# A change to a kernel

A Trainium2 kernel in raw Bass for eight cores. Each change is traced through the code before it is run; then its result is given, and at the end why.

## The inputs

From the reference program:

~~~python
kernel_name = 'mk_flamingo_gated_d2_seqx_r8_c17f87'
~~~

The reference program's inputs, by name, type and shape, before any split over the cores:

~~~text
x: float32 [8, 256, 128]
ctx_1024: float32 [8, 256, 128]
g_xattn: float32 [2]
g_ffn: float32 [2]
L0_ffn_weight: float8_e4m3fn [128, 128]
L0_ffn_weight_scale: float32 []
L0_ffn_bias: float32 [128]
L1_xattn_wq: float32 [128, 128]
L1_xattn_wk: float32 [128, 128]
L1_xattn_wv: float32 [128, 128]
L1_xattn_wo: float32 [128, 128]
L1_xattn_rel_bias: float32 [32, 16]
L1_ffn_wg: float32 [128, 8]
L1_ffn_w1: float32 [8, 128, 128]
L1_ffn_w3: float32 [8, 128, 128]
~~~

## The kernel

This version passes the check below. Parts that the changes do not touch are left out, as marked.

~~~python
import math
from contextlib import ExitStack
import numpy as np
import concourse.bass as bass
from concourse import mybir
CORES = 8
S, D, H = 256, 128, 16
DH = D // H
P = 128
NT = S // P
NE = 8
EPS = 1e-5
NBUCKETS, MAXDIST = 32, 128
FP8_MAX = 448.0
NEG = -1.0e30
HG = 4
NG = H // HG
NP = H // 2
SLOTS = 8
ROWS = SLOTS * DH
Q_HIGH, Q_MID, Q_LOW = slice(0, 3), slice(3, 6, 2), slice(4, 5)
K_HIGH, K_MID, K_LOW = slice(2, 5), slice(1, 6, 4), slice(0, 1)
MAX_SLOT = 6
UNITS0 = 3 * NG
PIECES = 4
W = NT * S - P
DVE_HEADS = (2, 5, 8, 10, 12, 14, 15)
def on_diagonal(n):
    return n % 3 == 0
def unit_heads(n):
    g, k = divmod(n, 3)
    return range(HG * g, HG * g + HG) if k == 0 else range(HG * g + 2 * (k - 1), HG * g + 2 * k)
def last_unit(p):
    return 3 * (p // 2) + 1 + p % 2
def order_of_layer0():
    at = {("table turn",): -9.0, ("table",): -8.5, ("distances",): 0.2, ("write",): 0.25, ("k1",): -4.8, ("k1 out",): -4.7}
    for i in range(PIECES):
        at["K", i] = -8.0 + 0.1 * i
        at["Q", i] = (-5.0, -4.9, 0.5, 3.2)[i]
        at["Q out", i] = (-4.95, 0.5, 2.1, 6.2)[i]
        for k in range(2):
            at["K out", i, k] = (-7.0 + k, -4.9 + 0.05 * k, 0.3 + 0.1 * k, 6.5 + 1.0 * k)[i]
    at["q high", 0], at["q high", 1], at["gates",] = -7.05, -6.4, 2.6
    at["k1 high",], at["v0",], at["k1 rest",], at["k1 middle",], at["k1 low",] = 8.2, 7.0, 12.1, 12.3, 12.6
    for n in range(UNITS0):
        at["first", n] = n
    for p in range(NP):
        at["max", p] = max(last_unit(p) + 3.05, 1.5 * p + 4.05)
        at["stack", p] = at["max", p] - 0.55
        for h in (2 * p, 2 * p + 1):
            at["second", h] = at["max", p] + min(1.05 + 0.5 * p, 2.05) + 0.75 * (h % 2)
            at["mask", h] = at["second", h] + 0.5
    for g in range(NG):
        for kb in range(NT):
            at["values", g, kb] = at["second", HG * g + HG - 1] + LAG[g] + 0.5 * kb
        at["out", g] = at["values", g, 1] + 0.6
    for g in range(NG):
        at["turn", g] = at["second", H - 1] + 0.3 + 0.01 * g if g < EARLY else at["values", NG - 1, 1] + 0.3 + 0.01 * g
    at["heads", 0], at["heads", 1] = at["out", NG - 1] - 0.01, at["out", NG - 1] + 0.5
    for i in range(PIECES):
        at["K1", i] = (17.36, 17.37, 19.1, 19.11)[i]
        for k in range(2):
            at["K1 out", i, k] = 18.4 + 0.1 * i + 0.05 * k
    for i in range(DECODE_STEPS):
        at["decode", i] = UNITS0 + 0.5 * i
    return sorted(at, key=at.get)
def order_of_layer1():
    at = {}
    for i in range(PIECES):
# ... lines 70 to 86 left out
    return sorted(at, key=at.get)
DECODE_STEPS = 9
EARLY = 2
LAG = (4.2, 3.2, 2.2, 1.2)
WARM = 12
PB = 3
DVE_STACKS = (range(NP), ())
DVE_Q = ((0, 1, 3), (0,))
ORDER0, ORDER1 = order_of_layer0(), order_of_layer1()
TOTAL = dict(
    ldx=16, ldn=16, ldt=16, ldrel=16, ldonehot=16, ldgates=32, ldw8=48, ldwk=16, ldwv=16, ldwq=16, ldwo=16,
    ldwg=16, ldw1=16, ldw3=16, distw=16, table=16 * NG, outw=16 * NT,
    rmax=1, tabT=1, tabTt=1, tab=1, distp=1, dist=1, tg=1, half=1, blank=5, filled=10, ident=6, blank1=2, masked=1, warm=1, decode=DECODE_STEPS,
    stats0=5, stats1=5, stats2=5, stats3=5, rstd0=1, rstd1=1, rstd2=1, rstd3=1, xn0=2, d1=2, center=1, wc=6, wcc=7,
    q0hi=2, q0dup=2, q0parts=4, q0low=2, k0hi=1, k0dup=1, k0parts=1, k0mid=1, k0low=1,
    q1hi=2, q1dup=2, q1parts=4, q1low=2, k1hi=1, k1rest=1, k1mid=1, k1low=1,
    K0t=4, K0a=6, K0v=2, Q0t=4, Q0a=1, Q0v=3, K1t=4, K1s=8, Q1t=4, Q1a=3, Q1v=1,
    s0=UNITS0, max0=UNITS0, B0t=NP, B0v=NP, st0=H, exp0=H, pm0=H, av0=NG, ocv0=NG, oT0=NG,
    s1=H, max1=H, B1t=NP, B1a=NP, st1=H, exp1=H, pmp1=H - len(DVE_HEADS), pmv1=len(DVE_HEADS), av1=NG, oc1=2, ocv1=2, oT1=NG,
    v0c=1, k1p=1, k1c=1, v1p=1, v1c=1, rd0=4, at0=4, x1=2, x1b=2, b8g=1,
    scale=5, xsw=1, fp8=8, qz=2, qzT=2, qzc=2, ff=2, x2=2, x2T=2, x2c=2, q1p=2, qs=1, qsa=1,
    rd1=4, at1=4, atT=2, atc=1, atv=1, wo=2, x3=2, x3T=2, x3c=1, x3v=1, lg=1, lgs=1, nm1=1, by_rs=4, above=2, ties=1, rank=1, gexp=2, gk=1,
    gsum=3, h1=4, h3=4, th=4, sil=4, ev=5, dga=8, mix=5, acc=1, part=2, y=2,
)
def gated_two_layer_kernel(nc, x, ctx_n, ctx_t, g_x, g_f, w8, w8s, b8, wq, wk, wv, wo, rel, wg, w1, w3,
                           onehot, out):
    f32, bf16, i32, u8 = mybir.dt.float32, mybir.dt.bfloat16, mybir.dt.int32, mybir.dt.uint8
    ALU, ACT, AX = mybir.AluOpType, mybir.ActivationFunctionType, mybir.AxisListType
    SCALE = 1.0 / math.sqrt(DH)
    dist_d = nc.dram_tensor("bias_by_distance", [H, 2 * S], f32).ap()
    with ExitStack() as ctx:
        def sb(name, shape, dt=f32):
            return ctx.enter_context(nc.sbuf_tensor(name, shape, dt))
        def pb(name):
            return ctx.enter_context(nc.psum_tensor(name, [P, 512], f32))
        sems = {n: ctx.enter_context(nc.semaphore(n)) for n in TOTAL}
        idf, idb = sb("idf", [P, P]), sb("idb", [P, P], bf16)
        causal = sb("causal", [P, HG, P], bf16)
        minus_half, before = sb("minus_half", [P, NT]), sb("before", [P, NE, NE])
# ... lines 126 to 129 left out
        g_s, tg, half = sb("g_s", [P, 4]), sb("tg", [P, 4]), sb("half", [P, 1])
        i1, i2, i3 = (sb(f"code{i}", [D, D], i32) for i in range(3))
        fa, fb, fc = (sb(f"field{i}", [D, D]) for i in range(3))
        relT, rmax, tabT, tab = sb("relT", [H, NBUCKETS]), sb("rmax", [H, 1]), sb("tabT", [H, NBUCKETS]), sb("tab", [NBUCKETS, H])
        onehot_s, dist = sb("onehot_s", [NBUCKETS, 2 * S]), sb("dist", [H, 2 * S])
# ... lines 135 to 140 left out
        d1, center = sb("d1", [P, NT, D]), sb("center", [P, P])
        x1, x1b, x2, x3, b8g = sb("x1", [P, NT, D]), sb("x1b", [P, NT, D]), sb("x2", [P, NT, D]), sb("x3", [P, NT, D]), sb("b8g", [P, D])
        qx, kx = ([sb(f"{n}x{i}", [P, NT * H, SLOTS, DH], bf16) for i in range(2)] for n in "qk")
        rq, rk = ([sb(f"r{n}{i}", [P, NT * H, DH]) for i in range(2)] for n in "qk")
        k1f = sb("k1f", [P, NT, D])
        qA, qB = ([sb(f"{n}{i}", [P, NP, S], bf16) for i in range(2)] for n in ("qA", "qB"))
        kS = [sb(f"kS{i}", [P, H, S], bf16) for i in range(2)]
        vals = [sb(f"vals{i}", [P, NT, H, DH + 1]) for i in range(2)]
        probs = [sb("probs0", [P, PB, HG, S + P]), sb("probs1", [P, PB, HG, NT * S])]
        o = [sb(f"o{i}", [P, NG, S]) for i in range(2)]
        rd, at = [sb(f"rd{i}", [P, NT, H]) for i in range(2)], [sb(f"at{i}", [P, NT, D]) for i in range(2)]
        amax, xs, inv, xsw = (sb(n, [P, NT]) for n in ("amax", "xs", "inv", "xsw"))
        yq, mg, qz = sb("yq", [P, NT, D]), sb("mg", [P, NT, D]), sb("qz", [P, NT, D], bf16)
# ... lines 154 to 160 left out
        pS, pE, pO, pX = ([pb(f"p{n}{i}") for i in range(2)] for n in "SEOX")
        half_bf = {id(t): t[:, :].bitcast(bf16) for t in pS + pE + pO + pX}
        pS.append(pX[1])
        scratch, blank = sb("scratch", [P, NT]), sb("blank", [P, 512], bf16)
        block = ctx.enter_context(nc.Block())
        def by_head(t):
            return t[:, :, :].rearrange("p c (h e) -> p (c h) e", e=DH)
        def slots(t, which):
            return t[:, :, which, :]
        HALF = NT * H // 2
        def query_row(c, h):
            return h // (H // 2) * HALF + c * (H // 2) + h % (H // 2)
        def key_row(c, h):
            return c * H + h
        def half_of(t, i):
            return t[:, :, i * D // 2:(i + 1) * D // 2].rearrange("p c (h e) -> p c h e", e=DH)
        def half_slots(t, i, which):
            return t[:, i * HALF:(i + 1) * HALF, which, :]
        def out_copied(layer, g):
            if layer == 0:
                return "ocv0", g + 1
            return ("oc1", g + 1) if g < 2 else ("ocv1", g - 1)
        def repeated(t, n):
            return t.unsqueeze(2).to_broadcast([P, t.shape[1], n, DH])
        def piece(t, i):
            return t[:, 2 * i:2 * i + 2, :].rearrange("p a s -> p (a s)")
        def queries_bank(layer, i):
            return (((pS[0], ("S", 0)), (pX[0], "X0"), (pE[0], ("E", 0)), (pO[0], ("O", 0))),
                    ((pE[0], ("E", 0)), (pE[1], ("E", 1)), (pX[0], "X0"), (pE[0], ("E", 0))))[layer][i]
        def keys_bank(i):
            return ((pE[0], ("E", 0)), (pE[1], ("E", 1)), (pO[0], ("O", 0)), (pO[1], ("O", 1)))[i]
        def queries_copied(layer, i):
            by_dve = i in DVE_Q[layer]
            return f"Q{layer}v" if by_dve else f"Q{layer}a", sum((j in DVE_Q[layer]) == by_dve for j in range(i + 1))
        def keys_copied(i):
            return "K0v" if i == 1 else "K0a", (2, 2, 4, 6)[i]
        def maxima_copied(layer, p):
            by_dve = p in DVE_STACKS[layer]
            return f"B{layer}v" if by_dve else f"B{layer}a", sum((j in DVE_STACKS[layer]) == by_dve for j in range(p + 1))
        def product_banks(t):
            return ((pX[0], "X0"), (pX[1], "X1")) if t == 2 else ((pS[t % 2], ("S", t % 2)), (pE[t % 2], ("E", t % 2))) if t < 2 else \
                ((pS[0], ("S", 0)), (pE[0], ("E", 0)))
        def queries_turned(layer, i):
            return half_bf[id(queries_bank(layer, i)[0])][:, 0:2 * S]
        def keys_turned(bank, k):
            return half_bf[id(bank)][rows_of(k), 0:2 * S].rearrange("p (a s) -> p a s", a=2)
        def rows_of(k):
            return slice(ROWS * k, ROWS * (k + 1))
        def key_piece(layer, i, k):
            return kS[layer][rows_of(k), 4 * i + k:4 * i + 4:2, :]
        def other_rows(layer, k):
            return kS[layer][rows_of(1 - k), k::2, :].bitcast(f32)
        def bias_of(h):
            a = ebias[:, h, 0:S]
            return bass.AP(a.tensor, a.offset, [a.ap[0], [P, NT], [1, S]])
        @block.sync
        def _(sp):
            def load(dst, src, sem):
                sp.dma_start(dst, src).then_inc(sems[sem], 16)
            load(x_s[:, :, :], x.rearrange("(c p) d -> p c d", p=P), "ldx")
            load(relT[:, :], rel, "ldrel")
# ... lines 222 to 235 left out
            sp.wait_ge(sems["dist"], TOTAL["dist"])
# ... lines 237 to 246 left out
        def _(act):
            def copy(dst, src, sem):
                nc.scalar.activation(dst, src, ACT.Copy).then_inc(sems[sem], 1)
            act.dma_start(ctxn[:, :, :], ctx_n.rearrange("(c p) d -> p c d", p=P)).then_inc(sems["ldn"], 16)
            act.wait_ge(sems["filled"], 1)
            nc.scalar.activation(scratch[:, :], minus_half[:, :], ACT.Exp).then_inc(sems["warm"], 1)
            def exponentials(layer, h):
                g, j = divmod(h, HG)
                if j == 0 and g >= PB:
                    act.wait_ge(sems[f"av{layer}"], g - PB + 1)
                act.wait_ge(sems[f"st{layer}"], h + 1)
                n = NT * S if layer else S + P
                nc.scalar.activation(probs[layer][:, g % PB, j, :], pE[h % 2][:, 0:n], ACT.Exp,
                                     scale=1.0 if layer else SCALE).then_inc(sems[f"exp{layer}"], 1)
            def query_copies(layer, i):
                act.wait_ge(sems[f"q{layer}hi"], i + 1)
                copy(half_slots(qx[layer], i, slice(1, 3)), repeated(half_slots(qx[layer], i, 0), 2), f"q{layer}dup")
            def common(layer, item):
                kind, i = item[0], item[1] if len(item) > 1 else None
                if kind == "Q out" and i not in DVE_Q[layer]:
                    act.wait_ge(sems[f"Q{layer}t"], i + 1)
                    copy(piece(qA[layer], i), queries_turned(layer, i), f"Q{layer}a")
                elif kind == "stack" and i not in DVE_STACKS[layer]:
                    act.wait_ge(sems[f"B{layer}t"], i + 1)
                    copy(qB[layer][:, i, :], half_bf[id(pX[0])][:, 0:S], f"B{layer}a")
                elif kind == "second":
                    exponentials(layer, i)
                elif kind == "out" and layer and i < 2:
                    act.wait_ge(sems[f"av{layer}"], i + 1)
                    copy(o[layer][:, i, :], pO[i % 2][:, 0:S], f"oc{layer}")
# ... lines 277 to 279 left out
            copy(slots(kx[0], K_MID), repeated(rk[0][:, :, :], 2), "k0mid")
            act.wait_ge(sems["rmax"], TOTAL["rmax"])
            nc.scalar.activation(tabT[:, :], relT[:, :], ACT.Exp, bias=rmax[:, 0:1]).then_inc(sems["tabT"], 1)
            for item in ORDER0:
                common(0, item)
                if item[0] == "K out" and item[1] != 1:
                    act.wait_ge(sems["K0t"], item[1] + 1)
                    copy(key_piece(0, *item[1:]), keys_turned(keys_bank(item[1])[0], item[2]), "K0a")
                elif item[0] == "q high":
                    query_copies(0, item[1])
                elif item[0] == "k1 out":
                    act.wait_ge(sems["k1p"], 1)
                    copy(k1f[:, :, :].rearrange("p c d -> p (c d)"), pS[1][:, 0:S], "k1c")
                elif item[0] == "k1 high":
# ... lines 294 to 296 left out
                elif item[0] == "gates":
                    act.wait_ge(sems["ldgates"], TOTAL["ldgates"])
                    nc.scalar.activation(tg[:, :], g_s[:, :], ACT.Tanh).then_inc(sems["tg"], 1)
                elif item[0] == "table":
                    act.wait_ge(sems["tabTt"], TOTAL["tabTt"])
                    copy(tab[:, :], pS[1][0:NBUCKETS, 0:H], "tab")
                elif item[0] == "write":
                    act.wait_ge(sems["distp"], TOTAL["distp"])
                    copy(dist[:, :], pX[1][0:H, :], "dist")
                elif item[0] == "K1 out":
                    i, k = item[1:]
                    act.wait_ge(sems["K1t"], i + 1)
                    if i == 0:
                        act.wait_ge(sems["blank1"], TOTAL["blank1"])
                    copy(key_piece(1, i, k), keys_turned((pS + pE)[i if i < 2 else i + 1], k), "K1s")
            act.wait_ge(sems["wc"], 2)
            copy(wqc[:, :], pS[0][:, 0:D], "wcc")
            copy(wgc[:, :], pS[0][:, D:D + NE], "wcc")
            for i, (w, bank) in enumerate(((w1c, pS[1]), (w1c, pE[0]), (w3c, pE[1]), (w3c, pS[0]))):
                act.wait_ge(sems["wc"], 3 + i)
                copy(w[:, i % 2 * 4 * D:(i % 2 + 1) * 4 * D], bank[:, :], "wcc")
            act.wait_ge(sems["ldwo"], TOTAL["ldwo"])
            nc.scalar.activation(wog[:, :], wo_s[:, :], ACT.Copy, scale=tg[:, 1:2]).then_inc(sems["wcc"], 1)
            act.wait_ge(sems["v1p"], 1)
            copy(vals[1][:, :, :, 0:DH], pE[0][:, 0:S].rearrange("p (c h e) -> p c h e", c=NT, h=H), "v1c")
# ... lines 322 to 328 left out
            act.wait_ge(sems["q1p"], 2)
            nc.scalar.activation(xn[2][:, 1, :], pS[1][:, 0:D], ACT.Copy, scale=rs[2][:, 1:2]).then_inc(sems["qsa"], 1)
            for i in range(2):
                query_copies(1, i)
# ... lines 333 to 338 left out
            def half_tanh(t):
                act.wait_ge(sems["h1"], t + 1)
                if t >= 2:
                    act.wait_ge(sems["sil"], t - 1)
                nc.scalar.activation(th[:, t % 2, :], product_banks(t)[0][0][:, :], ACT.Tanh, scale=rh[:, t // 2:t // 2 + 1]).then_inc(sems["th"], 1)
            def diagonals(t):
                for j in range(4):
                    e = 4 * (t % 2) + j
                    nc.scalar.activation(diag[:, t - 2, j, :], idf[:, :], ACT.Copy, scale=gk[:, 1, e:e + 1]).then_inc(sems["dga"], 1)
# ... lines 348 to 360 left out
        def _(pool):
            def fill(ins):
                ins.then_inc(sems["filled"], 1)
            fill(pool.memset(minus_half[:, :], -0.5))
            fill(pool.memset(blank[:, :], 0.0))
            for t in (idb, idf):
                pool.memset(t[:, :], 1.0).then_inc(sems["ident"], 1)
            pool.wait_ge(sems["ident"], 2)
            for t in (idb, idf):
                pool.affine_select(out=t[:, :], in_=t[:, :], compare_op=ALU.is_ge, fill=0.0, base=0,
                                   pattern=[[1, P]], channel_multiplier=-1).then_inc(sems["ident"], 1)
            pool.wait_ge(sems["ident"], 4)
            for t in (idb, idf):
                pool.affine_select(out=t[:, :], in_=t[:, :], compare_op=ALU.is_ge, fill=0.0, base=0,
                                   pattern=[[-1, P]], channel_multiplier=1).then_inc(sems["ident"], 1)
            pool.wait_ge(sems["blank"], 1)
            fill(pool.memset(kx[0][:, :, MAX_SLOT, 0:1], 1.0))
            pool.wait_ge(sems["filled"], 3)
            fill(pool.memset(other_rows(0, 1), 0.0))
            pool.wait_ge(sems["filled"], 4)
            def root(i):
                pool.wait_ge(sems[f"stats{i}"], TOTAL[f"stats{i}"])
                r = rs[i] if i < 3 else rh
                pool.tensor_tensor(r[:, :], r[:, :], minus_half[:, :], ALU.pow).then_inc(sems[f"rstd{i}"], 1)
            root(0)
            pool.wait_ge(sems["k0mid"], 1)
            pool.tensor_tensor(kx[0][:, :, K_LOW.start, :], rk[0][:, :, :], kx[0][:, :, K_MID.start, :],
                               ALU.subtract).then_inc(sems["k0low"], 1)
            fill(pool.memset(causal[:, :, :], 0.0))
            pool.wait_ge(sems["filled"], 5)
            fill(pool.affine_select(out=causal[:, :, :], in_=causal[:, :, :], compare_op=ALU.is_ge, fill=NEG, base=0,
                                    pattern=[[0, HG], [-1, P]], channel_multiplier=1))
            for t in vals:
                fill(pool.memset(t[:, :, :, DH:DH + 1], 1.0))
            pool.wait_ge(sems["blank"], 3)
            fill(pool.memset(kx[1][:, :, MAX_SLOT, 0:1], 1.0))
            fill(pool.memset(before[:, :, :], 1.0))
            pool.wait_ge(sems["filled"], TOTAL["filled"])
            pool.affine_select(out=before[:, :, :], in_=before[:, :, :], compare_op=ALU.is_gt, fill=0.0, base=0,
                               pattern=[[1, NE], [-1, NE]], channel_multiplier=0).then_inc(sems["masked"], 1)
            for ready, k in (("masked", 0), ("blank1", 1)):
                pool.wait_ge(sems[ready], 1)
                pool.memset(other_rows(1, k), 0.0).then_inc(sems["blank1"], 1)
            pool.wait_ge(sems["blank1"], TOTAL["blank1"])
            for item in ORDER0:
                if item[0] == "mask":
                    h = item[1]
                    pool.wait_ge(sems["exp0"], h + 1)
                    pu = probs[0][:, h // HG % PB, h % HG, :].rearrange("p (b t) -> p b t", t=P)[:, 0:3:2, :]
                    pool.affine_select(out=pu, in_=pu, compare_op=ALU.is_ge, fill=0.0, base=0,
                                       pattern=[[0, NT], [1, P]], channel_multiplier=-1).then_inc(sems["pm0"], 1)
            pool.tensor_scalar(center[:, :], idf[:, :], 1.0 / D, None, ALU.subtract).then_inc(sems["center"], 1)
            pool.wait_ge(sems["tg"], TOTAL["tg"])
            pool.wait_ge(sems["ldw8"], TOTAL["ldw8"])
            pool.tensor_scalar(b8g[:, :], b8_s[:, :], tg[:, 2:3], None, ALU.mult).then_inc(sems["b8g"], 1)
            root(1)
            pool.wait_ge(sems["b8g"], TOTAL["b8g"])
# ... lines 418 to 427 left out
            pool.wait_ge(sems["half"], TOTAL["half"])
# ... lines 429 to 433 left out
            pool.tensor_tensor(nmr[:, :], nm1[:, :], rs[3][:, :], ALU.mult).then_inc(sems["by_rs"], 1)
            pool.tensor_scalar(rsq[:, :], rs[3][:, :], half[:, 0:1], None, ALU.mult).then_inc(sems["by_rs"], 1)
            pool.wait_ge(sems["by_rs"], 3)
            pool.tensor_tensor(rsq[:, :], rsq[:, :], rs[3][:, :], ALU.mult).then_inc(sems["by_rs"], 1)
# ... lines 438 to 448 left out
        def _(dve):
            v = nc.vector
            def raised(ins, sem):
                ins.then_inc(sems[sem], 1)
            for t in (kx[0], qx[0], kx[1], qx[1]):
                raised(v.memset(t[:, :, MAX_SLOT:, :].rearrange("p n s e -> p n (s e)").bitcast(f32), 0.0), "blank")
            raised(v.memset(other_rows(0, 0), 0.0), "blank")
            def stats(i, src, ready):
                for c in range(NT):
                    if ready:
                        dve.wait_ge(sems[ready], c + 1)
                    v.bn_stats(bn[i][:, c, :], src[:, c, :]).then_inc(sems[f"stats{i}"], 1)
                for c in range(NT):
                    dve.wait_ge(sems[f"stats{i}"], c + 1)
                    v.bn_aggr(mv[i][:, c, :], bn[i][:, c, :]).then_inc(sems[f"stats{i}"], 1)
                dve.wait_ge(sems[f"stats{i}"], 2 * NT)
                if i < 3:
                    v.tensor_scalar(rs[i][:, :], mv[i][:, :, 1], EPS, None, ALU.add).then_inc(sems[f"stats{i}"], 1)
                else:
                    v.tensor_scalar(rh[:, :], mv[i][:, :, 1], EPS, 4.0, ALU.add, ALU.mult).then_inc(sems[f"stats{i}"], 1)
            def normalise(i, src):
                dve.wait_ge(sems[f"rstd{i}"], TOTAL[f"rstd{i}"])
                for c in range(NT):
                    v.tensor_scalar(xn[i][:, c, :], src[:, c, :], mv[i][:, c, 0:1], rs[i][:, c:c + 1],
                                    ALU.subtract, ALU.mult).then_inc(sems[f"xn{i}"], 1)
            def split_queries(layer, src):
                q, t, r = f"q{layer}", qx[layer], rq[layer]
                def slot(i, which):
                    return half_slots(t, i, which).rearrange("p (c h) e -> p c h e", c=NT)
                def rests(i):
                    return r[:, i * HALF:(i + 1) * HALF, :]
                def high(i):
                    v.tensor_copy(slot(i, 0), half_of(src, i)).then_inc(sems[q + "hi"], 1)
                def rest(i):
                    dve.wait_ge(sems[q + "hi"], i + 1)
                    v.tensor_tensor(rests(i).rearrange("p (c h) e -> p c h e", c=NT), half_of(src, i), slot(i, 0),
                                    ALU.subtract).then_inc(sems[q + "parts"], 1)
                def middle(i):
                    dve.wait_ge(sems[q + "parts"], 2 * i + 1)
                    v.tensor_copy(half_slots(t, i, Q_MID), repeated(rests(i), 2)).then_inc(sems[q + "parts"], 1)
                def low(i):
                    dve.wait_ge(sems[q + "parts"], 2 * i + 2)
                    v.tensor_tensor(half_slots(t, i, Q_LOW.start), rests(i), half_slots(t, i, Q_MID.start),
                                    ALU.subtract).then_inc(sems[q + "low"], 1)
# ... lines 493 to 507 left out
            v.tensor_reduce(rmax[:, :], relT[:, :], AX.X, ALU.max, negate=True).then_inc(sems["rmax"], 1)
# ... lines 509 to 515 left out
                    dve.wait_ge(sems["decode"], step)
# ... lines 517 to 528 left out
            def stack_piece(layer, i):
                dve.wait_ge(sems[f"Q{layer}t"], i + 1)
                v.tensor_copy(piece(qA[layer], i), queries_turned(layer, i)).then_inc(sems[f"Q{layer}v"], 1)
            def stack_maxima(layer, p):
                dve.wait_ge(sems[f"B{layer}t"], p + 1)
                v.tensor_copy(qB[layer][:, p, :], half_bf[id(pX[0])][:, 0:S]).then_inc(sems[f"B{layer}v"], 1)
            def maxima(layer, n):
                dve.wait_ge(sems[f"s{layer}"], n + 1)
                slot = qx[layer][:, :, MAX_SLOT, 0]
                if layer:
                    dst, width = slot[:, query_row(0, n):query_row(1, n) + 1:H // 2], S
                else:
                    c, hs = 0 if on_diagonal(n) else 1, unit_heads(n)
                    dst, width = slot[:, query_row(c, hs.start):query_row(c, hs.start) + len(hs)], P if on_diagonal(n) else S
                v.tensor_reduce(dst, pS[n % 3][:, :].rearrange("p (n k) -> p n k", k=width), AX.X, ALU.max,
                                negate=True).then_inc(sems[f"max{layer}"], 1)
            def out_copy(layer, g):
                dve.wait_ge(sems[f"av{layer}"], g + 1)
                v.tensor_copy(o[layer][:, g, :], pO[g % 2][:, 0:S]).then_inc(sems[f"ocv{layer}"], 1)
            def heads_out(layer, last):
                hs = slice(HG * EARLY, H) if last else slice(0, HG * EARLY)
                n = hs.stop - hs.start
                dve.wait_ge(sems[f"oT{layer}"], NG if last else EARLY)
                ot = [pX[c][:, :].rearrange("p (h r) -> p h r", h=H)[:, hs, :] for c in range(NT)]
                for c in range(NT):
                    v.reciprocal(rd[layer][:, c, hs], ot[c][:, :, DH]).then_inc(sems[f"rd{layer}"], 1)
                for c in range(NT):
                    dve.wait_ge(sems[f"rd{layer}"], c + 1 + (NT if last else 0))
                    v.tensor_tensor(at[layer][:, c, :].rearrange("p (h e) -> p h e", h=H)[:, hs, :], ot[c][:, :, 0:DH],
                                    rd[layer][:, c, hs].unsqueeze(2).to_broadcast([P, n, DH]), ALU.mult).then_inc(sems[f"at{layer}"], 1)
            for item in ORDER0:
                if item[0] == "Q out" and item[1] in DVE_Q[0]:
                    stack_piece(0, item[1])
                elif item[0] == "K out" and item[1] == 1:
                    dve.wait_ge(sems["K0t"], item[1] + 1)
                    v.tensor_copy(key_piece(0, *item[1:]), keys_turned(keys_bank(item[1])[0], item[2])).then_inc(sems["K0v"], 1)
                elif item[0] == "first":
                    maxima(0, item[1])
                elif item[0] == "stack" and item[1] in DVE_STACKS[0]:
                    stack_maxima(0, item[1])
                elif item[0] == "k1 rest":
                    dve.wait_ge(sems["k1hi"], 1)
# ... lines 571 to 584 left out
            dve.wait_ge(sems["tg"], TOTAL["tg"])
            raised(v.tensor_scalar(half[:, :], tg[:, 3:4], 0.5, None, ALU.mult), "half")
# ... lines 587 to 666 left out
            dve.wait_ge(sems["masked"], TOTAL["masked"])
# ... lines 668 to 673 left out
            def silu(t):
                dve.wait_ge(sems["th"], t + 1)
                v.scalar_tensor_tensor(out=sil[:, t % 2, :], in0=th[:, t % 2, :], scalar=1.0, in1=product_banks(t)[0][0][:, :],
                                       op0=ALU.add, op1=ALU.mult).then_inc(sems["sil"], 1)
            def experts(t, cols=slice(0, 4 * D)):
                dve.wait_ge(sems["sil"], t + 1)
                dve.wait_ge(sems["h3"], t + 1)
                v.tensor_tensor(ev[:, t, :, :].rearrange("p e d -> p (e d)")[:, cols], sil[:, t % 2, cols], product_banks(t)[1][0][:, cols],
                                ALU.mult).then_inc(sems["ev"], 1)
# ... lines 683 to 714 left out
        def _(pe):
            mm, tr = nc.tensor.matmul, nc.tensor.transpose
            read_by = {}
            def take(bank, sem=None, k=None):
                if bank in read_by:
                    reader, count = read_by[bank]
                    pe.wait_ge(sems[reader], count)
                read_by[bank] = (sem, k)
            def turn_piece(bank, src, row, i, sem):
                dst = half_bf[id(bank)]
                for a in range(2):
                    for c in range(NT):
                        n = row(c, 2 * (2 * i + a))
                        last = tr(dst[:, a * S + c * P:a * S + (c + 1) * P], src[:, n:n + 2, :, :].rearrange("p h s e -> p (h s e)"), idb[:, :])
                last.then_inc(sems[sem], 1)
            def turn_queries(layer, i):
                if i % 2 == 0:
                    pe.wait_ge(sems[f"q{layer}dup"], i // 2 + 1)
                    pe.wait_ge(sems[f"q{layer}low"], i // 2 + 1)
                bank, name = queries_bank(layer, i)
                take(name, *queries_copied(layer, i))
                turn_piece(bank, qx[layer], query_row, i, f"Q{layer}t")
            def operands(layer, stack, h):
                return stack[layer][:, h // 2, :], kS[layer][:, h, :]
            def first_pass(layer, n):
                dst = pS[n % 3]
                take("X1" if n % 3 == 2 else ("S", n % 3), f"max{layer}", n + 1)
                if layer == 0 and n == 0:
                    pe.wait_ge(sems["filled"], 6)
                if layer == 0 and n % 3 == 0:
                    copied, k = keys_copied(n // 3)
                    pe.wait_ge(sems[copied], k)
                    copied, k = queries_copied(0, n // 3)
                    pe.wait_ge(sems[copied], k)
                if layer and n % HG == 0:
                    copied, k = queries_copied(1, n // HG)
                    pe.wait_ge(sems[copied], k)
                if layer:
                    q, k = operands(1, qA, n)
                    for c in range(NT):
                        last = mm(dst[:, c * S:(c + 1) * S], q[:, c * P:(c + 1) * P], k, start=True, stop=True)
                elif on_diagonal(n):
                    mm(dst[:, :], idb[:, :], causal[:, :, :].rearrange("p h k -> p (h k)"), start=True, stop=False, skip_group_check=True)
                    for j, h in enumerate(unit_heads(n)):
                        q, k = operands(0, qA, h)
                        last = mm(dst[:, j * P:(j + 1) * P], q[:, 0:P], k[:, 0:P], start=False, stop=(j == HG - 1), skip_group_check=True)
                else:
                    diagonal = dst[:, :].rearrange("p (h k) -> p h k", k=S)[:, :, P:S]
                    mm(diagonal, idb[:, :], causal[:, 0:2, :], start=True, stop=False, skip_group_check=True)
                    for j, h in enumerate(unit_heads(n)):
                        q, k = operands(0, qA, h)
                        last = mm(dst[:, j * S:(j + 1) * S], q[:, P:S], k, start=False, stop=(j == 1), skip_group_check=True)
                last.then_inc(sems[f"s{layer}"], 1)
            def turn_maxima(layer, p):
                take("X0", *maxima_copied(layer, p))
                pe.wait_ge(sems[f"max{layer}"], 2 * p + 2 if layer else last_unit(p) + 1)
                dst = half_bf[id(pX[0])]
                for c in range(NT):
                    n = query_row(c, 2 * p)
                    last = tr(dst[:, c * P:(c + 1) * P], qx[layer][:, n:n + 2, :, :].rearrange("p h s e -> p (h s e)"), idb[:, :])
                last.then_inc(sems[f"B{layer}t"], 1)
            def second_pass(layer, h):
                dst = pE[h % 2]
                take(("E", h % 2), f"exp{layer}", h + 1)
                copied, k = maxima_copied(layer, h // 2)
                pe.wait_ge(sems[copied], k)
                q, k = operands(layer, qB, h)
                mm(dst[:, 0:S], k[:, 0:P], q, start=True, stop=True)
                if layer:
                    last = mm(dst[:, S:2 * S], k[:, P:S], q, start=True, stop=True)
                else:
                    last = mm(dst[:, S:S + P], k[:, P:S], q[:, P:S], start=True, stop=True)
                last.then_inc(sems[f"st{layer}"], 1)
# ... lines 788 to 791 left out
                        pe.wait_ge(sems["filled"], TOTAL["filled"])
# ... lines 793 to 812 left out
            def turn_heads(layer, g):
                copied, k = out_copied(layer, g)
                pe.wait_ge(sems[copied], k)
                if g in (0, EARLY):
                    for c in range(NT):
                        take(f"X{c}", f"at{layer}", NT if g == 0 else NT + c + 1)
                for c in range(NT):
                    last = tr(pX[c][:, g * P:(g + 1) * P], o[layer][:, g, c * P:(c + 1) * P], idf[:, :])
                last.then_inc(sems[f"oT{layer}"], 1)
            def turn(dst, src, ident_, ready, sem):
                for c in range(NT):
                    pe.wait_ge(sems[ready], c + 1)
                    last = tr(dst[:, c * P:(c + 1) * P], src[:, c, :], ident_)
                last.then_inc(sems[sem], 1)
            def by_token(dst, lhs, w, sem):
                for c in range(NT):
                    last = mm(dst[:, c * D:(c + 1) * D], lhs[:, c * P:(c + 1) * P], w[:, :], start=True, stop=True)
                last.then_inc(sems[sem], 1)
            def common(layer, item):
                kind, i = item[0], item[1] if len(item) > 1 else None
                if kind == "Q":
                    turn_queries(layer, i)
                elif kind == "first":
                    first_pass(layer, i)
                elif kind == "max":
                    turn_maxima(layer, i)
                elif kind == "second":
                    second_pass(layer, i)
                elif kind == "values":
                    values(layer, i, item[2])
                elif kind == "turn":
                    turn_heads(layer, i)
            pe.wait_ge(sems["filled"], 2)
            for i in range(WARM):
                mm(pS[i % 2][:, :], blank[:, 0:P], blank[:, :], start=True, stop=True)
            pe.wait_ge(sems["ident"], TOTAL["ident"])
            for item in ORDER0:
                if item[0] == "K":
                    if item[1] == 0:
                        pe.wait_ge(sems["blank"], TOTAL["blank"])
                        pe.wait_ge(sems["filled"], 4)
                        pe.wait_ge(sems["k0dup"], 1)
                        pe.wait_ge(sems["k0low"], 1)
                    bank, name = keys_bank(item[1])
                    take(name, *keys_copied(item[1]))
                    turn_piece(bank, kx[0], key_row, item[1], "K0t")
                elif item[0] == "k1":
# ... lines 860 to 863 left out
                elif item[0] == "table turn":
                    take(("S", 1), "tab", 1)
                    pe.wait_ge(sems["tabT"], TOTAL["tabT"])
                    tr(pS[1][0:NBUCKETS, 0:H], tabT[:, :], idf[0:H, 0:H]).then_inc(sems["tabTt"], 1)
                elif item[0] == "K1":
                    i = item[1]
                    if i == 0:
                        pe.wait_ge(sems["k1low"], TOTAL["k1low"])
                    take(("S", i) if i < 2 else ("E", i - 2), "K1s", 2 * (i + 1))
                    turn_piece((pS + pE)[i if i < 2 else i + 1], kx[1], key_row, i, "K1t")
                elif item[0] == "distances":
                    take("X1", "dist", 1)
                    pe.wait_ge(sems["ldonehot"], TOTAL["ldonehot"])
                    mm(pX[1][0:H, :], tab[:, :], onehot_s[:, :], start=True, stop=True).then_inc(sems["distp"], 1)
                else:
                    common(0, item)
            pe.wait_ge(sems["center"], TOTAL["center"])
            pe.wait_ge(sems["ldwq"], TOTAL["ldwq"])
            take(("S", 0), "wcc", 2)
            mm(pS[0][:, 0:D], center[:, :], wq_s[:, :], start=True, stop=True).then_inc(sems["wc"], 1)
            pe.wait_ge(sems["ldwg"], TOTAL["ldwg"])
            mm(pS[0][:, D:D + NE], center[:, :], wg_s[:, :], start=True, stop=True).then_inc(sems["wc"], 1)
            pe.wait_ge(sems["ldw1"], TOTAL["ldw1"])
            pe.wait_ge(sems["ldw3"], TOTAL["ldw3"])
            for i, (w, bank, name) in enumerate(((w1_s, pS[1], ("S", 1)), (w1_s, pE[0], ("E", 0)), (w3_s, pE[1], ("E", 1)), (w3_s, pS[0], ("S", 0)))):
                take(name, "wcc", 3 + i)
                mm(bank[:, :], center[:, :], w[:, i % 2 * 4:i % 2 * 4 + 4, :].rearrange("p e d -> p (e d)"), start=True, stop=True).then_inc(sems["wc"], 1)
            pe.wait_ge(sems["ldwv"], TOTAL["ldwv"])
            take(("E", 0), "v1c", 1)
# ... lines 893 to 897 left out
            pe.wait_ge(sems["decode"], TOTAL["decode"])
# ... lines 899 to 910 left out
            pe.wait_ge(sems["K1s"], TOTAL["K1s"])
# ... lines 912 to 933 left out
            def expert_products(t):
                c, cols = t // 2, slice(t % 2 * 4 * D, (t % 2 + 1) * 4 * D)
                for (bank, name), w, sem, freed in zip(product_banks(t), (w1c, w3c), ("h1", "h3"), ("sil", "ev")):
                    take(name, freed, t + 1)
                    mm(bank[:, :], x3T[:, c * P:(c + 1) * P], w[:, cols], start=True, stop=True).then_inc(sems[sem], 1)
            def expert_sum(t):
                pe.wait_ge(sems["dga"], 4 * (t - 1))
                for j in range(4):
                    if j % 2 == 0:
                        pe.wait_ge(sems["ev"], t + 1 + (j // 2 if t == 3 else 0))
                    last = mm(pO[1][:, 0:D], diag[:, t - 2, j, :], ev[:, t, j, :], start=(t == 2 and j == 0), stop=(t == 3 and j == 3))
                if t == 3:
                    last.then_inc(sems["acc"], 1)
# ... lines 947 to 951 left out
def kernel(**inputs):
# ... lines 953 to 977 left out
    args = [nc.dram_tensor(n, per_core[0][n].shape, _mybir.dt.from_np(per_core[0][n].dtype), kind="ExternalInput").ap()
            for n in arguments]
    args.append(nc.dram_tensor("out", (S, D), _mybir.dt.float32, kind="ExternalOutput").ap())
# ... lines 981 to 984 left out
~~~

## The check

Each version is built for the chip and then run in the instruction-level simulator with its race detector on. The run must end, and the outputs must be finite and agree with the reference within bounds. A version can fail by a data race, a semaphore race, a deadlock, NaN or inf, wrong values, a read of memory that it has not written, or a refusal by the build. The simulator fills memory that was never written with NaN and refuses most reads of bytes that still belong to an earlier tile.

## Change 1, to the kernel above

~~~diff
--- before.py
+++ after.py
@@ -26,20 +26,22 @@
 W = NT * S - P
 DVE_HEADS = (2, 5, 8, 10, 12, 14, 15)
 def on_diagonal(n):
-    return n % 3 == 0
+    return n % 6 in (2, 3)
 def unit_heads(n):
-    g, k = divmod(n, 3)
-    return range(HG * g, HG * g + HG) if k == 0 else range(HG * g + 2 * (k - 1), HG * g + 2 * k)
+    half, k = divmod(n, 6)
+    if k in (2, 3):
+        return range(2 * HG * half + k - 2, 2 * HG * (half + 1), 2)
+    first = HG * (2 * half + k // 4) + k % 2
+    return range(first, first + 3, 2)
 def last_unit(p):
-    return 3 * (p // 2) + 1 + p % 2
+    return 6 * (p // 4) + (3, 5)[p // 2 % 2]
 def order_of_layer0():
     at = {("table turn",): -9.0, ("table",): -8.5, ("distances",): 0.2, ("write",): 0.25, ("k1",): -4.8, ("k1 out",): -4.7}
     for i in range(PIECES):
         at["K", i] = -8.0 + 0.1 * i
         at["Q", i] = (-5.0, -4.9, 0.5, 3.2)[i]
         at["Q out", i] = (-4.95, 0.5, 2.1, 6.2)[i]
-        for k in range(2):
-            at["K out", i, k] = (-7.0 + k, -4.9 + 0.05 * k, 0.3 + 0.1 * k, 6.5 + 1.0 * k)[i]
+        at["K out", i] = (-7.0, -4.9, 0.3, 6.5)[i]
     at["q high", 0], at["q high", 1], at["gates",] = -7.05, -6.4, 2.6
     at["k1 high",], at["v0",], at["k1 rest",], at["k1 middle",], at["k1 low",] = 8.2, 7.0, 12.1, 12.3, 12.6
     for n in range(UNITS0):
@@ -59,8 +61,7 @@
     at["heads", 0], at["heads", 1] = at["out", NG - 1] - 0.01, at["out", NG - 1] + 0.5
     for i in range(PIECES):
         at["K1", i] = (17.36, 17.37, 19.1, 19.11)[i]
-        for k in range(2):
-            at["K1 out", i, k] = 18.4 + 0.1 * i + 0.05 * k
+        at["K1 out", i] = 18.4 + 0.1 * i
     for i in range(DECODE_STEPS):
         at["decode", i] = UNITS0 + 0.5 * i
     return sorted(at, key=at.get)
@@ -96,11 +97,11 @@
 TOTAL = dict(
     ldx=16, ldn=16, ldt=16, ldrel=16, ldonehot=16, ldgates=32, ldw8=48, ldwk=16, ldwv=16, ldwq=16, ldwo=16,
     ldwg=16, ldw1=16, ldw3=16, distw=16, table=16 * NG, outw=16 * NT,
-    rmax=1, tabT=1, tabTt=1, tab=1, distp=1, dist=1, tg=1, half=1, blank=5, filled=10, ident=6, blank1=2, masked=1, warm=1, decode=DECODE_STEPS,
+    rmax=1, tabT=1, tabTt=1, tab=1, distp=1, dist=1, tg=1, half=1, blank=4, filled=9, ident=6, masked=1, warm=1, decode=DECODE_STEPS,
     stats0=5, stats1=5, stats2=5, stats3=5, rstd0=1, rstd1=1, rstd2=1, rstd3=1, xn0=2, d1=2, center=1, wc=6, wcc=7,
     q0hi=2, q0dup=2, q0parts=4, q0low=2, k0hi=1, k0dup=1, k0parts=1, k0mid=1, k0low=1,
     q1hi=2, q1dup=2, q1parts=4, q1low=2, k1hi=1, k1rest=1, k1mid=1, k1low=1,
-    K0t=4, K0a=6, K0v=2, Q0t=4, Q0a=1, Q0v=3, K1t=4, K1s=8, Q1t=4, Q1a=3, Q1v=1,
+    K0t=4, K0a=3, K0v=1, Q0t=4, Q0a=1, Q0v=3, K1t=4, K1s=4, Q1t=4, Q1a=3, Q1v=1,
     s0=UNITS0, max0=UNITS0, B0t=NP, B0v=NP, st0=H, exp0=H, pm0=H, av0=NG, ocv0=NG, oT0=NG,
     s1=H, max1=H, B1t=NP, B1a=NP, st1=H, exp1=H, pmp1=H - len(DVE_HEADS), pmv1=len(DVE_HEADS), av1=NG, oc1=2, ocv1=2, oT1=NG,
     v0c=1, k1p=1, k1c=1, v1p=1, v1c=1, rd0=4, at0=4, x1=2, x1b=2, b8g=1,
@@ -144,7 +145,7 @@
         rq, rk = ([sb(f"r{n}{i}", [P, NT * H, DH]) for i in range(2)] for n in "qk")
         k1f = sb("k1f", [P, NT, D])
         qA, qB = ([sb(f"{n}{i}", [P, NP, S], bf16) for i in range(2)] for n in ("qA", "qB"))
-        kS = [sb(f"kS{i}", [P, H, S], bf16) for i in range(2)]
+        kS = [sb(f"kS{i}", [P, NP, S], bf16) for i in range(2)]
         vals = [sb(f"vals{i}", [P, NT, H, DH + 1]) for i in range(2)]
         probs = [sb("probs0", [P, PB, HG, S + P]), sb("probs1", [P, PB, HG, NT * S])]
         o = [sb(f"o{i}", [P, NG, S]) for i in range(2)]
@@ -193,7 +194,7 @@
             by_dve = i in DVE_Q[layer]
             return f"Q{layer}v" if by_dve else f"Q{layer}a", sum((j in DVE_Q[layer]) == by_dve for j in range(i + 1))
         def keys_copied(i):
-            return "K0v" if i == 1 else "K0a", (2, 2, 4, 6)[i]
+            return "K0v" if i == 1 else "K0a", (1, 1, 2, 3)[i]
         def maxima_copied(layer, p):
             by_dve = p in DVE_STACKS[layer]
             return f"B{layer}v" if by_dve else f"B{layer}a", sum((j in DVE_STACKS[layer]) == by_dve for j in range(p + 1))
@@ -202,14 +203,10 @@
                 ((pS[0], ("S", 0)), (pE[0], ("E", 0)))
         def queries_turned(layer, i):
             return half_bf[id(queries_bank(layer, i)[0])][:, 0:2 * S]
-        def keys_turned(bank, k):
-            return half_bf[id(bank)][rows_of(k), 0:2 * S].rearrange("p (a s) -> p a s", a=2)
+        def keys_turned(bank):
+            return half_bf[id(bank)][:, 0:2 * S]
         def rows_of(k):
             return slice(ROWS * k, ROWS * (k + 1))
-        def key_piece(layer, i, k):
-            return kS[layer][rows_of(k), 4 * i + k:4 * i + 4:2, :]
-        def other_rows(layer, k):
-            return kS[layer][rows_of(1 - k), k::2, :].bitcast(f32)
         def bias_of(h):
             a = ebias[:, h, 0:S]
             return bass.AP(a.tensor, a.offset, [a.ap[0], [P, NT], [1, S]])
@@ -284,7 +281,7 @@
                 common(0, item)
                 if item[0] == "K out" and item[1] != 1:
                     act.wait_ge(sems["K0t"], item[1] + 1)
-                    copy(key_piece(0, *item[1:]), keys_turned(keys_bank(item[1])[0], item[2]), "K0a")
+                    copy(piece(kS[0], item[1]), keys_turned(keys_bank(item[1])[0]), "K0a")
                 elif item[0] == "q high":
                     query_copies(0, item[1])
                 elif item[0] == "k1 out":
@@ -304,11 +301,9 @@
                     act.wait_ge(sems["distp"], TOTAL["distp"])
                     copy(dist[:, :], pX[1][0:H, :], "dist")
                 elif item[0] == "K1 out":
-                    i, k = item[1:]
+                    i = item[1]
                     act.wait_ge(sems["K1t"], i + 1)
-                    if i == 0:
-                        act.wait_ge(sems["blank1"], TOTAL["blank1"])
-                    copy(key_piece(1, i, k), keys_turned((pS + pE)[i if i < 2 else i + 1], k), "K1s")
+                    copy(piece(kS[1], i), keys_turned((pS + pE)[i if i < 2 else i + 1]), "K1s")
             act.wait_ge(sems["wc"], 2)
             copy(wqc[:, :], pS[0][:, 0:D], "wcc")
             copy(wgc[:, :], pS[0][:, D:D + NE], "wcc")
@@ -375,9 +370,6 @@
                                    pattern=[[-1, P]], channel_multiplier=1).then_inc(sems["ident"], 1)
             pool.wait_ge(sems["blank"], 1)
             fill(pool.memset(kx[0][:, :, MAX_SLOT, 0:1], 1.0))
-            pool.wait_ge(sems["filled"], 3)
-            fill(pool.memset(other_rows(0, 1), 0.0))
-            pool.wait_ge(sems["filled"], 4)
             def root(i):
                 pool.wait_ge(sems[f"stats{i}"], TOTAL[f"stats{i}"])
                 r = rs[i] if i < 3 else rh
@@ -387,7 +379,7 @@
             pool.tensor_tensor(kx[0][:, :, K_LOW.start, :], rk[0][:, :, :], kx[0][:, :, K_MID.start, :],
                                ALU.subtract).then_inc(sems["k0low"], 1)
             fill(pool.memset(causal[:, :, :], 0.0))
-            pool.wait_ge(sems["filled"], 5)
+            pool.wait_ge(sems["filled"], 4)
             fill(pool.affine_select(out=causal[:, :, :], in_=causal[:, :, :], compare_op=ALU.is_ge, fill=NEG, base=0,
                                     pattern=[[0, HG], [-1, P]], channel_multiplier=1))
             for t in vals:
@@ -398,10 +390,6 @@
             pool.wait_ge(sems["filled"], TOTAL["filled"])
             pool.affine_select(out=before[:, :, :], in_=before[:, :, :], compare_op=ALU.is_gt, fill=0.0, base=0,
                                pattern=[[1, NE], [-1, NE]], channel_multiplier=0).then_inc(sems["masked"], 1)
-            for ready, k in (("masked", 0), ("blank1", 1)):
-                pool.wait_ge(sems[ready], 1)
-                pool.memset(other_rows(1, k), 0.0).then_inc(sems["blank1"], 1)
-            pool.wait_ge(sems["blank1"], TOTAL["blank1"])
             for item in ORDER0:
                 if item[0] == "mask":
                     h = item[1]
@@ -452,7 +440,6 @@
                 ins.then_inc(sems[sem], 1)
             for t in (kx[0], qx[0], kx[1], qx[1]):
                 raised(v.memset(t[:, :, MAX_SLOT:, :].rearrange("p n s e -> p n (s e)").bitcast(f32), 0.0), "blank")
-            raised(v.memset(other_rows(0, 0), 0.0), "blank")
             def stats(i, src, ready):
                 for c in range(NT):
                     if ready:
@@ -539,7 +526,7 @@
                     dst, width = slot[:, query_row(0, n):query_row(1, n) + 1:H // 2], S
                 else:
                     c, hs = 0 if on_diagonal(n) else 1, unit_heads(n)
-                    dst, width = slot[:, query_row(c, hs.start):query_row(c, hs.start) + len(hs)], P if on_diagonal(n) else S
+                    dst, width = slot[:, query_row(c, hs.start):query_row(c, hs[-1]) + 1:2], P if on_diagonal(n) else S
                 v.tensor_reduce(dst, pS[n % 3][:, :].rearrange("p (n k) -> p n k", k=width), AX.X, ALU.max,
                                 negate=True).then_inc(sems[f"max{layer}"], 1)
             def out_copy(layer, g):
@@ -561,7 +548,7 @@
                     stack_piece(0, item[1])
                 elif item[0] == "K out" and item[1] == 1:
                     dve.wait_ge(sems["K0t"], item[1] + 1)
-                    v.tensor_copy(key_piece(0, *item[1:]), keys_turned(keys_bank(item[1])[0], item[2])).then_inc(sems["K0v"], 1)
+                    v.tensor_copy(piece(kS[0], item[1]), keys_turned(keys_bank(item[1])[0])).then_inc(sems["K0v"], 1)
                 elif item[0] == "first":
                     maxima(0, item[1])
                 elif item[0] == "stack" and item[1] in DVE_STACKS[0]:
@@ -735,16 +722,17 @@
                 take(name, *queries_copied(layer, i))
                 turn_piece(bank, qx[layer], query_row, i, f"Q{layer}t")
             def operands(layer, stack, h):
-                return stack[layer][:, h // 2, :], kS[layer][:, h, :]
+                return stack[layer][rows_of(h % 2), h // 2, :], kS[layer][rows_of(h % 2), h // 2, :]
             def first_pass(layer, n):
                 dst = pS[n % 3]
                 take("X1" if n % 3 == 2 else ("S", n % 3), f"max{layer}", n + 1)
                 if layer == 0 and n == 0:
-                    pe.wait_ge(sems["filled"], 6)
-                if layer == 0 and n % 3 == 0:
-                    copied, k = keys_copied(n // 3)
+                    pe.wait_ge(sems["filled"], 5)
+                if layer == 0 and n % 6 in (0, 2):
+                    i = 2 * (n // 6) + n % 6 // 2
+                    copied, k = keys_copied(i)
                     pe.wait_ge(sems[copied], k)
-                    copied, k = queries_copied(0, n // 3)
+                    copied, k = queries_copied(0, i)
                     pe.wait_ge(sems[copied], k)
                 if layer and n % HG == 0:
                     copied, k = queries_copied(1, n // HG)
@@ -850,7 +838,7 @@
                 if item[0] == "K":
                     if item[1] == 0:
                         pe.wait_ge(sems["blank"], TOTAL["blank"])
-                        pe.wait_ge(sems["filled"], 4)
+                        pe.wait_ge(sems["filled"], 3)
                         pe.wait_ge(sems["k0dup"], 1)
                         pe.wait_ge(sems["k0low"], 1)
                     bank, name = keys_bank(item[1])
@@ -869,7 +857,7 @@
                     i = item[1]
                     if i == 0:
                         pe.wait_ge(sems["k1low"], TOTAL["k1low"])
-                    take(("S", i) if i < 2 else ("E", i - 2), "K1s", 2 * (i + 1))
+                    take(("S", i) if i < 2 else ("E", i - 2), "K1s", i + 1)
                     turn_piece((pS + pE)[i if i < 2 else i + 1], kx[1], key_row, i, "K1t")
                 elif item[0] == "distances":
                     take("X1", "dist", 1)
~~~

### Trace

1. The hunks, in order.
- `on_diagonal`, `unit_heads`, `last_unit`: twelve first-pass units regrouped by parity within each half of eight heads.
- `order_of_layer0`: "K out" and "K1 out" lose index k. `last_unit` also feeds `at["max", p]`, and through it stack, second, mask and values.
- `TOTAL`: blank 5→4, filled 10→9, blank1 gone, K0a 3, K0v 1, K1s 4.
- `kS`: [P, H, S]→[P, NP, S].
- `keys_copied`: (1, 1, 2, 3). `keys_turned` covers all rows; `key_piece` and `other_rows` go.
- ACT: K0a and K1s copies, one per piece, the blank1 wait dropped.
- Pool: three `other_rows` memsets and their waits dropped; causal waits filled 4.
- DVE: one memset dropped, `maxima` destination step 2, one K0v copy.
- PE: `operands` takes 64 rows; `first_pass` waits filled 5 and piece i at n%6 in (0, 2); K waits filled 3; K1s count i+1.

2. Unit coverage. For n=0..5 the heads are (0,2), (1,3), (0,2,4,6), (1,3,5,7), (4,6), (5,7); for n=6..11 the same plus 8. Units 2, 3, 8 and 9 are the diagonals. Every head gets one diagonal and one off-diagonal unit. `last_unit` is 3, 3, 5, 5, 9, 9, 11, 11, which matches.

3. `maxima` destination. `query_row(c,h)` is h//8*16 + c*8 + h%8. For n=2, rows 0..6 by 2 give 4 columns against 512/128=4. For n=5, c=1, rows 13 and 15 give 2 against 512/256=2. For n=11, rows 29 and 31 give 2. Shapes agree.

4. Row tiles. `rows_of(h % 2)` gives partitions 0-63 or 64-127 for both operands. Could two row tiles write one bank together? The Trainium skill's PSUM page says that such writes from different row tiles collide. Each unit holds one parity, the second pass uses `pE[h % 2]` for one head, and layer 1 writes one head per bank. The mask matmul spans all 128 rows, so it shares rows with either tile rather than forming a disjoint one. Within one unit the question closes at the step of 2 in both ranges of `unit_heads`.

5. Does each key row get written? `kx[0]` slots 6 and 7 come from the DVE memset and slot 6 element 0 from Pool, with the remaining slots from the splits. `piece(kS[0], i)` is all 128 partitions of pairs 2i and 2i+1, and `turn_piece` writes exactly two pairs times 256 columns. Pieces 0..3 fill all eight pairs, so the removed zero rows have no reader.

6. Filled counts: minus_half 1, blank 2, kx0 3, causal 4, causal select 5, vals 6 and 7, kx1 8, before 9. The waits 3, 4, 5 and TOTAL=9 match. `blank` raises 4, and `blank` 3 still means kx[1].

7. Piece waits. Unit 0 waits piece 0; unit 2 waits piece 1, needed by heads 4 to 7; unit 6 waits piece 2; unit 8 piece 3. K0a is 1, 2, 3 for pieces 0, 2, 3, and K0v 1 for piece 1. K out 3 at 6.5 and Q out 3 at 6.2 stand before first 8. These counts hold.

8. New times. `at["max", p] = max(last_unit(p) + 3.05, 1.5 * p + 4.05)` gives 6.05, 6.05, 8.05, 8.55, 12.05, 12.05, 14.05, 14.55. Stacks stay in order of p, and the ties at 6.05 fall in insertion order. `max 1` on PE waits B0v 1, raised by stack 0, whose own wait B0t 1 was met by `max 0`. No cycle there.

9. Second-pass times: `at["max", p] + min(1.05 + 0.5 * p, 2.05) + 0.75 * (h % 2)`. For p=0: h0 at 7.10, h1 at 7.85. For p=1: h2 at 6.05+1.55=7.60, h3 at 8.35. Sorted, the order is h0, h2, h1, h3. Before the change, max 0 was 4.05 and max 1 was 5.55, giving h0 5.10, h1 5.85, h2 7.10, h3 7.85, in head order. Do the counts survive the new order?

10. ACT follows the same list. `act.wait_ge(sems[f"st{layer}"], h + 1)`: h0 needs 1; h2 needs 3, met once PE has issued h0, h2, h1; h1 needs 2; h3 needs 4. The exponentials finish as h0→exp0=1, h2→2, h1→3, h3→4.

11. PE bank claims use `take(("E", h % 2), f"exp{layer}", h + 1)`. Bank E0: h0 records 1; h2 waits exp0≥1, correct, and records 3. Bank E1: h1 waits K0v 1 and records (exp0, 2). Then h3 waits exp0≥2. That value comes from the exponential of h2, which reads `pE[0]`. The exponential of h1, which reads `pE[1]`, raises the third count. So h3 may start writing `pE[1]` before or during ACT's read of h1's scores.

12. Does something else order it? Between h1 (7.85) and h3 (8.35) PE runs first 8 at 8.0 and max 2 at 8.05. First 8 waits max0, K0a 3 and Q0v 3; max 2 waits X0's B0v reader and max0≥6. h3 itself adds only B0v 2. The DVE items behind them depend on first-pass scores, and K out 3 on ACT is at 6.5, earlier than all of these exponentials. No wait reaches past exp h1, so nothing orders the pair.

13. The pattern repeats: h4 10.10, h6 10.60, h5 10.85, h7 11.35. Sixth exponential is h6, yet h7 waits exp0≥6 to overwrite h5's bank. Pairs 4 and 5 tie at 12.05, giving h8, h10, h9, h11, and h11 has the same gap; the last half ends with h15 likewise.

14. Deadlock question: ACT's h2 wants st0≥3, and PE issues h1 needing only K0v and B0v, so st0 reaches 3. PE's h3 then gets exp0=2. It moves on.

15. Masks: Pool runs h0, h2, h1, h3 waiting exp0 1, 3, 2, 4. By the time it reaches h1, count 3 is already seen, so those reads are ordered. K1s with counts i+1 also matches one copy per piece. The body of `values` is left out and is not needed.

16. Weighing: layouts, counts and row tiles hold. The parity grouping raises `last_unit(0)` to 3, which permutes the second pass while the semaphore counts still assume head order. The forecast is a data race on `pE[1]`: PE's second pass of head 3 writes against ACT's exponential of head 1. The missing order holds on every schedule; wrong values would be only a possible consequence.

Verdict before the run: it fails with a data race (chance of passing: 4 in 100).

### Result

The version failed with a data race.

~~~text
PsumBankConflict: PSUM bank conflict (core 0): PE WRITE(pE1) and the earlier Activation READ(pE1) both use PSUM bank 3, partitions 0-31, and nothing orders them: the earlier instruction is Activation instruction #19 and engine PE is only synchronized with Activation instructions through #18.
Prior Instruction I-117 : ACT Activation wait:S[st0]>=2 out=[dt.float32@probs0_set+384:[[4608, 128], [1, 384]]] in=[dt.float32@pE1_set:[[512, 128], [1, 384]], 0, 0.35355339059327373, 0] func=ActivationFunctionType.Exp  update:S[exp0]++1
Current Instruction I-886 :  PE Matmult wait:S[B0v]>=2 out=[dt.float32@pE1_set:[[512, 128], [1, 256]]] in=[dt.bfloat16@qB0_set+131328:[[2048, 64], [1, 256]], dt.bfloat16@kS0_set+131328:[[2048, 64], [1, 128]]] start_tensor_calc=True stop_tensor_calc=True tile_size=(64, 128) tile_position=(64, 0) 
~~~

## Trying a fix

Steps 9 to 11 found this fault: PE #I-886 is head 3's write (B0v>=2), Activation #19 (I-117, st0>=2) head 1's read of pE1, while exp0>=2 reaches only #18. Second passes must sort in head order for every st0, exp0 and pm0 count; the "max" times decide that.

~~~diff
--- before.py
+++ after.py
@@ -48,5 +48,5 @@
         at["first", n] = n
     for p in range(NP):
-        at["max", p] = max(last_unit(p) + 3.05, 1.5 * p + 4.05)
+        at["max", p] = max(last_unit(p) + 3.05 + p % 2, 1.5 * p + 4.05)
         at["stack", p] = at["max", p] - 0.55
         for h in (2 * p, 2 * p + 1):
~~~

The "max" times become 6.05, 7.05, 8.05, 9.05, 12.05, 13.05, 14.05 and 15.05, and heads 0 to 15 sort from 7.10 to 17.85 in order, masks too. The counts then name the right exponentials. The risk is the shifted order: K1 turns 0 and 1 now precede head 15, though they use the S banks and wait only for their readers and k1low. Stacks still follow their last units. Left-out lines of `values` remain a small doubt. Chance of passing: 88 in 100.

The patched version passed the check.

The pass confirms that ascending head order, up to head 15 at 17.85, closes the race. It does not test another cure, and the patched version was not run on a chip. "Second passes must sort in head order" is too strong: another place to mend is the counts, which could follow the sorted position. Bank `pE[0]` shows it too: head 4 waits for the 3 that head 2 recorded, and that count is safe although it comes from head 1's exponential, because head 2's exponential is the second. The patch cures the fault and keeps the parity grouping; it gives up the planned times of the odd pairs' turns and the interleaving of neighbouring pairs.

## Why change 1 failed

A count releases a bank safely only if it cannot be reached before that bank's reader has completed. Here ACT raises `exp0` in the order of its list, so the reader's own increment must be at or before that count. The code takes this for granted: `take` records `h + 1`. Before the change, times in head order kept it true.

The Trainium skill's PSUM page gives the chip side: a TensorE write against a ScalarE read in one bank and quadrant at once raises PSUM_COLLISION and can corrupt the read. On a chip the two accesses could overlap, since nothing orders them (not run).

The trace in hindsight. The forecast was right and by the true cause. Steps 9 to 11 decided it, and their times, counts and banks recompute correctly, as do the `first 8` and `max 2` waits of step 12 and the repeats of step 13.

One phrase is false. Step 10: "met once PE has issued h0, h2, h1"; st0 reaches 3 when those three have completed, since the increment sits on the last matmul of each. The conclusion stands.

The result confirms the pair of heads 1 and 3. The later pairs of step 13 were not reported; the patched version's head order removes them too. Step 5 rests in part on left-out lines, since no printed line writes the `K_HIGH` slots of `kx[0]`; the order and the counts that decide the case are printed.

To carry over. When a schedule is sorted from computed times and a bank is released by a count such as `h + 1`, recompute the sorted order after any change to those times and check that head h's own increment is still among the first `h + 1`.
